# A change to a kernel

A Trainium2 kernel in raw Bass. Each change is traced through the code before it is run; then its result is given, and at the end why.

## The inputs

The reference program's inputs, by name, type and shape:

~~~text
L0_attn_x: float32 [32, 256, 128]
L0_attn_A: float32 [32, 32]
L0_attn_Bm: float32 [32, 32]
L0_attn_C: float32 [128, 32]
L0_attn_D: float32 [128]
L0_attn_W_in: float32 [32, 128]
L0_attn_b_in: float32 [32]
L0_ffn_gate_w: float32 [8, 128]
L0_ffn_gate_b: float32 [8]
L0_ffn_w1: float32 [8, 512, 128]
L0_ffn_b1: float32 [8, 512]
L0_ffn_w2: float32 [8, 128, 512]
L0_ffn_b2: float32 [8, 128]
L1_attn_Wqkv_w: float32 [3072, 128]
L1_attn_Wqkv_b: float32 [3072]
L1_attn_Wo_w: float32 [128, 1024]
L1_attn_Wo_b: float32 [128]
L1_attn_ghost: float32 [16]
L1_ffn_Wq: float32 [128, 128]
L1_ffn_bq: float32 [128]
L1_ffn_Wk: float32 [128, 128]
L1_ffn_bk: float32 [128]
L1_ffn_Wv: float32 [128, 128]
L1_ffn_bv: float32 [128]
L1_ffn_Wo: float32 [128, 128]
L1_ffn_bo: float32 [128]
L1_ffn_ln1_g: float32 [128]
L1_ffn_ln1_b: float32 [128]
L1_ffn_ln2_g: float32 [128]
L1_ffn_ln2_b: float32 [128]
L1_ffn_gate_w: float32 [128, 8]
L1_ffn_gate_b: float32 [8]
L1_ffn_W1: float32 [8, 128, 512]
L1_ffn_b1: float32 [8, 512]
L1_ffn_W2: float32 [8, 512, 128]
L1_ffn_b2: float32 [8, 128]
~~~

## The kernel

This version passes the check below. Parts that the changes do not touch are left out, as marked.

~~~python
from contextlib import ExitStack, contextmanager
import concourse.bass as bass
from concourse import mybir
ALU = mybir.AluOpType
ACT = mybir.ActivationFunctionType
F32 = mybir.dt.float32
BF16 = mybir.dt.bfloat16
I32 = mybir.dt.int32
AX_X = mybir.AxisListType.X
P = 128
BATCH, SEQ, D = 32, 256, 128
TOKENS = BATCH * SEQ
TILES = TOKENS // P
EXPERTS, HIDDEN = 8, 512
HC = HIDDEN // P
SLOTS = 256
EPS = 1e-5
CHUNKS = 4
CT = TILES // CHUNKS
N_STATE = 32
NEG = -1.0e30
NBUF = 4
def expert_tiles(assigned):
    n = assigned // SLOTS + EXPERTS - 1
    return -(-n // NBUF) * NBUF
class Chain:
    def __init__(self, eng, sem):
        self.eng, self.sem, self.n = eng, sem, 0
# ... lines 29 to 32 left out
def over(ap, n, axis):
    a = ap.unsqueeze(axis)
    shape = list(a.shape)
    shape[axis] = n
    return a.to_broadcast(shape)
# ... lines 38 to 41 left out
def clear(nc, t):
    nc.clear_and_free_semaphores(t["semaphores"])
    nc.all_engine_barrier()
    t["semaphores"] = []
def constants(nc, t):
    with semaphore(nc, t, "const_step") as step, nc.Block() as block:
        @block.gpsimd
        def _(pool):
# ... lines 50 to 60 left out
            link(nc.gpsimd.affine_select(out=t["future_k"][:], in_=t["zero_b"][:], compare_op=ALU.is_ge,
                                         fill=NEG, base=0, pattern=[[1, P]], channel_multiplier=-1))
            link(nc.gpsimd.iota(t["rank8"][:], pattern=[[-1, EXPERTS]], base=EXPERTS, channel_multiplier=0,
                                allow_small_or_imprecise_dtypes=True))
            n = t["tile_no"].shape[1]
# ... lines 66 to 72 stand in the diff
        self.step = sem(name + "_dve_step")
        self.centred, self.squared = sem(name + "_centred"), sem(name + "_squared")
        self.summed, self.rooted = sem(name + "_summed"), sem(name + "_rooted")
        self.sq = sb(name + "_sq", [P, CT, D], F32)
        self.mean = sb(name + "_mean", [P, CT], F32)
# ... lines 78 to 80 left out
    def vector(self, link, c, src, out):
# ... lines 82 to 84 left out
        nc.vector.tensor_tensor(out, src, over(self.mean[:], D, 2), ALU.subtract).then_inc(self.centred, 1)
        link.eng.wait_ge(self.squared, c + 1)
        nc.vector.tensor_reduce(self.var[:], self.sq[:], AX_X, ALU.add).then_inc(self.summed, 1)
# ... lines 88 to 90 left out
    def scalar(self, act, c, out, eps):
# ... lines 92 to 97 left out
        nc.scalar.activation(self.std[:], self.var[:], ACT.Sqrt, bias=eps, scale=1.0 / D).then_inc(self.rooted, 1)
# ... lines 99 to 104 left out
def route(nc, dve, link, t, r, n_assign, n_tiles, counted, ready):
    n = n_assign * TILES
    dve.wait_ge(counted, 1)
    flat = lambda x: x[:].rearrange("p t e -> p (t e)")
    ps = lambda x: x[:, 0:n_assign, :].rearrange("p b n -> p (b n)")
    link(nc.vector.tensor_copy(flat(r["total"]), ps(r["ps_total"])))
# ... lines 111 to 120 left out
    link(nc.vector.tensor_tensor_scan(r["last"][:], t["ones"][:, 0:EXPERTS], r["count"][:], 0.0,
                                      ALU.mult, ALU.add))
    link(nc.vector.tensor_tensor(r["base"][:], r["last"][:], r["count"][:], ALU.subtract))
    link(nc.vector.tensor_scalar(r["base"][:], r["base"][:], float(SLOTS), None, ALU.mult))
# ... lines 125 to 127 left out
    link(nc.vector.tensor_copy(r["slot"][:], r["slot_f"][:]))
    link(nc.vector.tensor_tensor(r["ended"][:], over(t["tile_no"][0:1, 0:n_tiles], EXPERTS, 2),
                                 over(r["last"][0:1, :], n_tiles, 1), ALU.is_ge))
# ... lines 131 to 133 left out
def route_counts(nc, pe, t, r, n_assign, counted):
# ... lines 135 to 138 left out
        last = nc.tensor.matmul(r["ps_total"][:, a, :], t["ones"][:], part, start=True, stop=True)
    last.then_inc(counted, 1)
def route_buffers(sb, pb, n_assign, n_tiles, keep, tag):
    n = n_assign * TILES
    return dict(
        keep,
        chosen=sb("chosen" + tag, [P, n, EXPERTS], F32), total=sb("total" + tag, [P, n, EXPERTS], F32),
        upto=sb("upto" + tag, [P, n, EXPERTS], F32), count=sb("count" + tag, [P, EXPERTS], F32),
        count_i=sb("count_i" + tag, [P, EXPERTS], I32), last=sb("last" + tag, [P, EXPERTS], F32),
        base=sb("base" + tag, [P, EXPERTS], F32), slot_f=sb("slot_f" + tag, [P, n], F32),
        ended=sb("ended" + tag, [1, n_tiles, EXPERTS], F32), expert_f=sb("expert_f" + tag, [1, n_tiles], F32),
        ps_rank=pb("ps_rank" + tag, [P, n_assign, 512], F32), ps_total=pb("ps_total" + tag, [P, n_assign, 512], F32))
def layer0_front(nc, t, d):
    with ExitStack() as ctx:
        def sb(name, shape, dt):
            return ctx.enter_context(nc.sbuf_tensor(name, shape, dt))
        def pb(name, shape, dt):
            return ctx.enter_context(nc.psum_tensor(name, shape, dt))
        def sem(name):
            return ctx.enter_context(semaphore(nc, t, name))
        x, xn, s = t["x"], t["xn"], t["s"]
# ... lines 160 to 171 left out
        h = sb("h", [P, 8, SEQ], F32)
        logits = sb("logits", [P, TILES, EXPERTS], F32)
# ... lines 174 to 184 stand in the diff
        step_done, h_ready = sem("step_done"), sem("h_ready")
        s_done, s_ready = sem("s_done"), sem("s_ready")
        g_done, g_ready = sem("g_done"), sem("g_ready")
        chosen_ready, counted, routed = sem("chosen_ready"), sem("counted"), sem("routed")
        dve_step = sem("dve_step")
        GROUPS = TILES // 4
        with nc.Block() as block:
            @block.sync
            def _(sp):
                for c in range(CHUNKS):
                    sp.dma_start(x[:, c * CT:(c + 1) * CT, :],
                                 d["x"].rearrange("(t p) d -> p t d", p=P)[:, c * CT:(c + 1) * CT, :])\
                      .then_inc(x_in[c], 16)
                sp.wait_ge(w_zero, 5)
                for g in range(4):
# ... lines 200 to 203 left out
                    sp.dma_start(cpad[q, g, :], d["CT"]).then_inc(w_in, 16)
                    sp.dma_start(b_in[q, :], d["b_in"]).then_inc(w_in, 16)
                sp.dma_start(win[:], d["W_inT"]).then_inc(w_in, 16)
# ... lines 207 to 232 stand in the diff
                for c in range(CHUNKS):
                    norm.scalar(act, c, xn[:, c * CT:(c + 1) * CT, :], t["eps"][:])
                    for g in range(4 * c, 4 * c + 4):
                        act.wait_ge(tr_done, g + 1)
                        nc.scalar.activation(xnT[:, g * 512:(g + 1) * 512], ps[:, g % 2, :],
                                             ACT.Copy).then_inc(xnT_ready, 1)
# ... lines 239 to 244 left out
                for c in range(4):
                    act.wait_ge(ub_done, c + 1)
                    nc.scalar.activation(hf[:, c * 512:(c + 1) * 512], ps[:, 4 + c % 2, :],
                                         ACT.Copy).then_inc(h0_ready, 1)
                for k in range(7):
                    act.wait_ge(sq_done, k + 1)
                    nc.scalar.activation(pw[:, k + 1, :], ps[:, k % 2, 0:P], ACT.Copy).then_inc(pw_ready, 1)
                    nc.scalar.activation(pwT[:, k + 1, :], ps[:, k % 2, P:2 * P], ACT.Copy).then_inc(pw_ready, 1)
# ... lines 253 to 259 left out
                        last = nc.tensor.transpose(ps[:, g % 2, i * P:(i + 1) * P], xn[:, 4 * g + i, :], t["ident"][:])
# ... lines 261 to 316 left out
            def _(dve):
                link = Chain(dve, dve_step)
                dve.wait_ge(w_zero, 5)
                for c in range(CHUNKS):
# ... lines 321 to 323 left out
                    nc.vector.tensor_copy(best[:, 0:1], t["eps"][:]).then_inc(xn_ready, 1)
                dve.wait_ge(w_in, W_ALL)
                for k in range(8):
                    d_ = 1 << k
                    for c in range(4):
# ... lines 329 to 334 left out
                        nc.vector.tensor_tensor(part, psv, part, ALU.add).then_inc(h_ready, 1)
                for q in range(GROUPS):
                    dve.wait_ge(s_done, q + 1)
                    nc.vector.tensor_tensor(s[:, 4 * q:4 * q + 4, :],
                                            ps[:, 4 + q % 2, :].rearrange("p (i d) -> p i d", d=D),
                                            over(d_bc[:], 4, 1), ALU.add).then_inc(s_ready, 1)
                for q in range(GROUPS):
                    dve.wait_ge(g_done, q + 1)
                    nc.vector.tensor_tensor(logits[:, 4 * q:4 * q + 4, :],
                                            ps[:, q % 2, :].rearrange("p (i d) -> p i d", d=P)[:, :, 0:EXPERTS],
                                            over(gb[:], 4, 1), ALU.add).then_inc(g_ready, 1)
                dve.wait_ge(g_ready, GROUPS)
                dve.wait_ge(xn_ready, CHUNKS)
                first_of(nc, link, r["chosen"][:], logits[:], best[:], r["total"][:], t["rank8"][:], TILES)
                nc.vector.tensor_copy(norm.mean[:, 0:1], t["eps"][:]).then_inc(chosen_ready, 1)
                route(nc, dve, link, t, r, 1, n_tiles, counted, routed)
def wait(eng, sem, value):
    if not isinstance(value, int) or value > 0:
        eng.wait_ge(sem, value)
def loaded(eng, sems, n, j, each=16):
    eng.wait_ge(sems[j], each * (n // NBUF + 1) if isinstance(n, int) else each // NBUF * (n - j) + each)
def experts(nc, t, d, tag, n_tiles, act_fn, expert):
    with ExitStack() as ctx:
        def sb(name, shape, dt):
            return ctx.enter_context(nc.sbuf_tensor(name + tag, shape, dt))
        def pb(name, shape, dt):
            return ctx.enter_context(nc.psum_tensor(name + tag, shape, dt))
        def sem(name):
            return ctx.enter_context(semaphore(nc, t, name + tag))
# ... lines 364 to 372 stand in the diff
        ps_x, ps_h, ps_y = (many(2, pb, n, s, F32) for n, s in (("ps_x", [P, 512]), ("ps_h", [P, 2, 512]),
                                                                ("ps_y", [P, 512])))
# ... lines 375 to 380 stand in the diff
            return not isinstance(n, int) or 0 <= n < n_tiles
        def loop(eng, step):
            for j in range(NBUF):
                step(j, j)
            with eng.Fori(1, groups - 1) as i:
                for j in range(NBUF):
                    step(NBUF * i + j, j)
            for j in range(NBUF):
                step(n_tiles - NBUF + j, j)
        with nc.Block() as block:
            @block.sync
            def _(sp):
                def load(n, j):
# ... lines 394 to 399 stand in the diff
                    wait(sp, y_ready, n - NBUF + 1)
                    sp.dma_start(w[j][:], d["w" + tag][bass.ds(e, 1)].rearrange("o p n -> p (o n)"))\
                      .then_inc(w_in[j], 16)
                for n in range(NBUF):
                    load(n, n)
                for j in range(NBUF):
                    load(NBUF + j, j)
                with sp.Fori(1, groups - 1) as i:
                    for j in range(NBUF):
# ... lines 409 to 421 stand in the diff
                    wait(act, down, n - 1)
                    loaded(act, w_in, n, j)
# ... lines 424 to 437 left out
            def _(dve):
                def turned(n, j):
                    dve.wait_ge(tr_done, n + 1)
                    wait(dve, up_b, n - 1)
                    nc.vector.tensor_copy(xT[j % 2][:], ps_x[j % 2][:, 0:SLOTS]).then_inc(xT_ready, 1)
                def hidden(n, j):
# ... lines 444 to 446 left out
                    for c in (2, 3):
                        ins = nc.vector.tensor_scalar(
                            hid[j % 2][:, c, :], ps_h[j % 2][:, 1, (c - 2) * SLOTS:(c - 1) * SLOTS],
                            w[j][:, B1 + c:B1 + c + 1], 0.0, ALU.add, ALU.max)
# ... lines 451 to 459 stand in the diff
                def step(n, j):
                    if exists(n + 2):
                        turned(n + 2, (j + 2) % NBUF)
# ... lines 463 to 469 left out
                loop(dve, step)
            @block.tensor
            def _(pe):
                def turn(n, j):
# ... lines 474 to 480 stand in the diff
                    loaded(pe, w_in, n, j)
                    for c in range(HC):
# ... lines 483 to 511 left out
def layer0_join(nc, t, d):
    with ExitStack() as ctx:
        def sb(name, shape, dt):
            return ctx.enter_context(nc.sbuf_tensor(name, shape, dt))
        def pb(name, shape, dt):
            return ctx.enter_context(nc.psum_tensor(name, shape, dt))
        def sem(name):
            return ctx.enter_context(semaphore(nc, t, name))
        x, xn, s = t["x"], t["xn"], t["s"]
# ... lines 521 to 524 left out
        got = [sem(f"got{c}") for c in range(CHUNKS)]
        gated, xn_ready = sem("gated"), sem("xn1_ready")
        tr_done, xnT_ready, xnT_out = sem("tr1_done"), sem("xnT1_ready"), [sem(f"xnT_out{i}") for i in range(4)]
        dve_step, x_out = sem("dve1_step"), sem("x_out")
        GROUPS = TILES // 4
# ... lines 530 to 543 stand in the diff
                for c in range(CHUNKS):
                    if c + 1 < CHUNKS:
                        silu(c + 1)
                    norm.scalar(act, c, xn[:, c * CT:(c + 1) * CT, :], t["eps"][:])
                    for q in range(4 * c, 4 * c + 4):
# ... lines 549 to 551 left out
                        nc.scalar.activation(xnT[:, q % 4, :], ps[:, q % 4, :], ACT.Copy).then_inc(xnT_ready, 1)
# ... lines 553 to 559 left out
                        last = nc.tensor.transpose(ps[:, q % 4, i * P:(i + 1) * P], xn[:, 4 * q + i, :], t["ident"][:])
                    last.then_inc(tr_done, 1)
            @block.sync
            def _(sp):
# ... lines 564 to 571 left out
                sp.wait_ge(x_out, 16 * CHUNKS)
            @block.vector
            def _(dve):
                link = Chain(dve, dve_step)
                for c in range(CHUNKS):
# ... lines 577 to 581 left out
                    nc.vector.tensor_copy(norm.mean[:, 0:1], t["eps"][:]).then_inc(xn_ready, 1)
# ... lines 583 to 594 left out
def by_fours(eng, count, step, last=4):
# ... lines 596 to 602 left out
def small_attention(nc, t, d):
    with ExitStack() as ctx:
        def sb(name, shape, dt):
            return ctx.enter_context(nc.sbuf_tensor("f_" + name, shape, dt))
        def pb(name, shape, dt):
            return ctx.enter_context(nc.psum_tensor("f_" + name, shape, dt))
        def sem(name):
            return ctx.enter_context(semaphore(nc, t, "f_" + name))
        def many(n, make, name, *more):
            return [make(f"{name}{b}", *more) for b in range(n)]
        H, T, N = HEADS_B, SEQ, BATCH
# ... lines 614 to 626 left out
        prob = many(2, sb, "prob", [P, 4, 2 * T], F32)
        o = many(2, sb, "o", [P, 4, T], F32)
        rec = sb("rec", [P, 2, H], F32)
        on = sb("on", [P, 2, D], F32)
        onT = sb("onT", [P, T], F32)
        ps_s, ps_t = (many(2, pb, n, [P, 2 * T], F32) for n in ("ps_s", "ps_t"))
# ... lines 633 to 639 left out
        st_done, exp_done, o_done, o_ready = sem("st_done"), sem("exp_done"), sem("o_done"), sem("o_ready")
        oT_done, rec_done, on_ready = sem("oT_done"), sem("rec_done"), sem("on_ready")
        back_done, onT_ready, z_done, z_ready = sem("back_done"), sem("onT_ready"), sem("z_done"), sem("z_ready")
        STACKED = 16 * 2 * len(PAIRS)
        W_ALL, FILLS = 16 * 8, 4 * 3 + 2 * 2
        def exists(m):
            return not isinstance(m, int) or 0 <= m < N
        def stages(m, j):
            return lambda k: (m + k, (j + k) % 4)
        with nc.Block() as block:
# ... lines 650 to 722 left out
            def _(act):
# ... lines 724 to 742 left out
                def turned(q, j):
                    act.wait_ge(mT_done, q + 1)
                    if exists(q - 4):
                        loaded(act, max_in, q - 4, j)
                    nc.scalar.activation(mT[j][:], ps_m[0:3 * H, 0:T], ACT.Copy).then_inc(mT_ready, 1)
# ... lines 748 to 775 left out
            def _(dve):
# ... lines 777 to 800 left out
                def divide(m, r):
                    rows = ps_r[:].rearrange("p (h c) -> p h c", c=32)
                    dve.wait_ge(oT_done, 2 * m + r + 1)
                    wait(dve, on_ready, 2 * m + r - 1)
                    nc.vector.reciprocal(rec[:, r, :], rows[:, :, 8]).then_inc(rec_done, 1)
                    dve.wait_ge(rec_done, 2 * m + r + 1)
                    wait(dve, back_done, m)
                    nc.vector.tensor_tensor(on[:, r, :].rearrange("p (h c) -> p h c", c=8), rows[:, :, 0:8],
                                            over(rec[:, r, :], 8, 2), ALU.mult).then_inc(on_ready, 1)
# ... lines 810 to 912 left out
                        last = nc.tensor.transpose(ps_m[:, r * P:(r + 1) * P], on[:, r, :], t["ident"][:])
# ... lines 914 to 967 left out
def layer1_route(nc, t, d):
    with ExitStack() as ctx:
        def sb(name, shape, dt):
            return ctx.enter_context(nc.sbuf_tensor(name, shape, dt))
        def pb(name, shape, dt):
            return ctx.enter_context(nc.psum_tensor(name, shape, dt))
        def sem(name):
            return ctx.enter_context(semaphore(nc, t, "r1_" + name))
        xn, s = t["xn"], t["s"]
# ... lines 977 to 979 left out
        prob = sb("prob1", [P, TILES, EXPERTS], F32)
        best, total = sb("best1", [P, TILES], F32), sb("total1s", [P, TILES], F32)
        norm = Norm(nc, sem, sb, "n2")
        ps = pb("ps_x1", [P, 2, 512], F32)
        n_tiles = expert_tiles(2 * TOKENS)
        r = route_buffers(sb, pb, 2, n_tiles, dict(slot=t["slot1"], expert=t["expert1"]), "1")
        ps_g = pb("ps_g1", [P, 2, 512], F32)
# ... lines 987 to 993 stand in the diff
            @block.sync
            def _(sp):
# ... lines 996 to 999 left out
                for c in range(CHUNKS):
                    sp.wait_ge(x1_ready, c + 1)
                    sp.dma_start(d["x1_rows"].rearrange("(t p) d -> p t d", p=P)[:, c * CT:(c + 1) * CT, :],
                                 xn[:, c * CT:(c + 1) * CT, :]).then_inc(x1_out, 16)
                sp.wait_ge(x1_out, 16 * CHUNKS)
# ... lines 1005 to 1015 stand in the diff
                    norm.scalar(act, c, s[:, c * CT:(c + 1) * CT, :], t["eps"][:])
                    for q in range(4 * c, 4 * c + 4):
# ... lines 1018 to 1020 left out
                        nc.scalar.activation(xT[:, q % 2, :], ps[:, q % 2, :], ACT.Copy).then_inc(xT_ready, 1)
                act.wait_ge(shifted, 1)
                nc.scalar.activation(prob[:], prob[:], ACT.Exp).then_inc(exp_ready, 1)
            @block.tensor
            def _(pe):
# ... lines 1026 to 1040 left out
                        last = nc.tensor.transpose(ps[:, q % 2, i * P:(i + 1) * P], xn[:, 4 * q + i, :], t["ident"][:])
# ... lines 1042 to 1045 left out
                pe.wait_ge(chosen_ready, 1)
                route_counts(nc, pe, t, r, 2, counted)
            @block.vector
            def _(dve):
# ... lines 1050 to 1069 left out
                nc.vector.tensor_tensor(prob[:], prob[:], over(best[:], EXPERTS, 2), ALU.subtract).then_inc(shifted, 1)
# ... lines 1071 to 1084 left out
                nc.vector.tensor_copy(best[:, 0:1], t["eps"][:]).then_inc(chosen_ready, 1)
                route(nc, dve, link, t, r, 2, n_tiles, counted, routed)
HEADS_A, DH_A = 16, 64
PAIRS_A = HEADS_A // 2
QKV = HEADS_A * DH_A
def causal_attention(nc, t, d):
    with ExitStack() as ctx:
        def sb(name, shape, dt):
            return ctx.enter_context(nc.sbuf_tensor("a_" + name, shape, dt))
        def pb(name, shape, dt):
            return ctx.enter_context(nc.psum_tensor("a_" + name, shape, dt))
        def sem(name):
            return ctx.enter_context(semaphore(nc, t, "a_" + name))
        def many(n, make, name, *more):
            return [make(f"{name}{b}", *more) for b in range(n)]
        T, N, HP = SEQ, BATCH, PAIRS_A
# ... lines 1101 to 1103 left out
        bq, bq_s, bk = sb("bq", [P, HP], F32), sb("bq_s", [P, HP], F32), sb("bk", [P, HP], F32)
        bv, bo = sb("bv", [P, QKV], F32), sb("bo", [P, D], F32)
        ghost = sb("ghost", [P, HEADS_A], F32)
        slab = many(2, sb, "slab", [P, T], F32)
# ... lines 1108 to 1114 stand in the diff
        ps_q, ps_t, ps_o = pb("ps_q", [P, 512], F32), pb("ps_t", [P, 2, 512], F32), pb("ps_o", [P, 512], F32)
        w_in, scaled_bias, slab_in = sem("w_in"), sem("scaled_bias"), many(2, sem, "slab_in")
        qk_done, qk_ready = sem("qk_done"), sem("qk_ready")
# ... lines 1118 to 1125 stand in the diff
            return not isinstance(m, int) or 0 <= m < N
        def ago(m, b, p, k):
            return (m, b, p - k) if p >= k else (m - 1, 1 - b, p - k + HP)
        def loop(eng, pair):
            def step(m, b, more):
                for p in range(HP):
                    pair(m, b, p)
            pipelined(eng, N, step)
            for p in range(OUT + 1):
                pair(N, 0, p)
# ... lines 1136 to 1141 left out
        with nc.Block() as block:
            @block.sync
            def _(sp):
                def load(q, b):
                    wait(sp, qk_done, HP * (q - 1))
                    sp.dma_start(slab[b][:], d["xnT"][:, bass.ds(q * T, T)]).then_inc(slab_in[b], 16)
# ... lines 1148 to 1155 left out
                    if more >= 2:
                        load(m + 2, b)
# ... lines 1158 to 1170 stand in the diff
                    act.wait_ge(qk_done, HP * m + p + 1)
                    wait(act, s_done, HP * m + p - 1)
# ... lines 1173 to 1175 left out
                def exps(m, b, p):
                    act.wait_ge(max_ready, HP * m + p + 1)
                    wait(act, t_done, HP * m + p - 3)
                    wait(act, totalled, HP * m + p - 1)
                    for h in range(2):
                        for q in range(2):
                            cols = slice(q * P, (2 * q + 1) * P)
                            last = nc.scalar.activation(prob[p % 4][:, h, cols], ps_s[p % 2][:, h, cols], ACT.Exp,
# ... lines 1184 to 1189 stand in the diff
                    nc.scalar.activation(o[b][:, p, :], ps_o[:, 0:T], ACT.Copy).then_inc(o_ready, 1)
                act.wait_ge(w_in, W_ALL)
                nc.scalar.activation(bq_s[:], bq[:], ACT.Copy, scale=SC).then_inc(scaled_bias, 1)
                act.wait_ge(scaled_bias, 1)
                queries_keys(0, 0, 0)
                def pair(m, b, p):
                    after, old = (m, b, p + 1) if p + 1 < HP else (m + 1, 1 - b, 0), ago(m, b, p, WEIGH)
                    if exists(after[0]):
# ... lines 1198 to 1203 stand in the diff
            @block.vector
            def _(dve):
                def values(m, b, n):
                    dve.wait_ge(v_done, 4 * m + n + 1)
                    wait(dve, o_done, HP * (m - 1) + 4 * (n // 2 + 1))
                    half, r = n // 2, n % 2
                    cols = slice(half * 512, (half + 1) * 512)
                    nc.vector.tensor_tensor(v[:, r, cols], ps_q[:], bv[:, cols], ALU.add).then_inc(v_ready, 1)
                def maxima(m, b, p):
                    dve.wait_ge(s_done, HP * m + p + 1)
                    wait(dve, exp_ready, HP * m + p - 1)
# ... lines 1215 to 1218 left out
                def invert(m, b, p):
                    dve.wait_ge(exp_ready, HP * m + p + 1)
                    wait(dve, rec_ready, HP * m + p)
# ... lines 1222 to 1233 stand in the diff
                                            ps_q[:, 0:2 * D].rearrange("p (r c) -> p r c", c=D),
                                            over(bo[:], 2, 1), ALU.add).then_inc(z_ready, 1)
# ... lines 1236 to 1253 left out
            def _(pe):
                def slab_wait(m, b):
                    pe.wait_ge(slab_in[b], 16 * ((m - b) // 2 + 1) if isinstance(m, int) else 8 * (m - b) + 16)
# ... lines 1257 to 1266 left out
                def scores(m, b, p):
                    pe.wait_ge(qk_ready, HP * m + p + 1)
                    wait(pe, exp_ready, HP * m + p - 1)
                    for h in range(2):
                        rows, out = slice(64 * h, 64 * h + 64), ps_s[p % 2]
                        for q in range(2):
                            nc.tensor.matmul(out[:, h, q * P:(2 * q + 1) * P], qT[p % 2][rows, q * P:(q + 1) * P],
                                             kT[p % 2][rows, 0:(q + 1) * P], start=True, stop=False)
                            last = nc.tensor.matmul(out[:, h, 2 * q * P:(2 * q + 1) * P], t["ident_b"][:],
                                                    t["future_q"][:], start=False, stop=True)
# ... lines 1277 to 1290 stand in the diff
                    for keys in range(2):
                        for h in range(2):
# ... lines 1293 to 1297 left out
                    last.then_inc(o_done, 1)
                def project_out(m, b):
                    pe.wait_ge(o_ready, HP * m + HP)
# ... lines 1301 to 1304 left out
                    last.then_inc(z_done, 1)
# ... lines 1306 to 1314 left out
                def pair(m, b, p):
                    after, before = (m, b, p + 1) if p + 1 < HP else (m + 1, 1 - b, 0), ago(m, b, p, 1)
                    if exists(m):
                        scores(m, b, p)
                    if exists(after[0]):
# ... lines 1320 to 1324 left out
                        if before[2] == OUT:
                            wait(pe, z_ready, m)
                        project(*after)
                    turned, weighed = ago(m, b, p, TURN), ago(m, b, p, WEIGH)
# ... lines 1329 to 1338 left out
                    if p == OUT and exists(m - 1):
                        if exists(after[0]):
                            pe.wait_ge(qk_ready, HP * m + p + 2)
                        project_out(m - 1, 1 - b)
                loop(pe, pair)
def layer1_join(nc, t, d):
    with ExitStack() as ctx:
        def sb(name, shape, dt):
            return ctx.enter_context(nc.sbuf_tensor(name, shape, dt))
        def sem(name):
            return ctx.enter_context(semaphore(nc, t, "j1_" + name))
# ... lines 1350 to 1354 left out
        w_in, x_in, x1_in = sem("w_in"), sem("x_in"), [sem("x1_in0"), sem("x1_in1")]
        got = [sem(f"got{c}") for c in range(CHUNKS)]
        inner, gated, done, out_done = sem("inner"), sem("gated"), sem("done"), sem("out_done")
        dve_step = sem("dve_step")
        def rows(name, c):
            return d[name].rearrange("(t p) d -> p t d", p=P)[:, c * CT:(c + 1) * CT, :]
        with nc.Block() as block:
            @block.sync
            def _(sp):
                for m, n in ((g2, "ln2_g"), (b2, "ln2_b")):
                    sp.dma_start(m[:], d[n].to_broadcast([P, D])).then_inc(w_in, 16)
                for c in range(CHUNKS):
                    sp.dma_start(x[:, c * CT:(c + 1) * CT, :], rows("x_rows", c)).then_inc(x_in, 16)
                for c in range(CHUNKS):
                    if c >= 2:
                        sp.wait_ge(inner, c - 1)
                    sp.dma_start(x1[:, c % 2, :, :], rows("x1_rows", c)).then_inc(x1_in[c % 2], 16)
                for c in range(CHUNKS):
                    sp.wait_ge(done, c + 1)
                    sp.dma_start(rows("out", c), x[:, c * CT:(c + 1) * CT, :]).then_inc(out_done, 16)
# ... lines 1375 to 1386 stand in the diff
                    part = y[0][:, c * CT:(c + 1) * CT, :]
                    norm.scalar(act, c, part, t["eps"][:])
# ... lines 1389 to 1391 left out
            def _(dve):
                link = Chain(dve, dve_step)
                dve.wait_ge(w_in, 32)
# ... lines 1395 to 1401 stand in the diff
                    link(nc.vector.tensor_tensor(y[0][:, q, :], y[0][:, q, :], y[1][:, q, :], ALU.add))
                    norm.vector(link, c, y[0][:, q, :], y[0][:, q, :])
                    link(nc.vector.tensor_tensor(y[0][:, q, :], y[0][:, q, :], over(g2[:], CT, 1), ALU.mult))
                    link(nc.vector.tensor_tensor(y[0][:, q, :], y[0][:, q, :], over(b2[:], CT, 1), ALU.add))
                    dve.wait_ge(x1_in[c % 2], 16 * (c // 2 + 1))
                    nc.vector.tensor_tensor(y[0][:, q, :], y[0][:, q, :], x1[:, c % 2, :, :], ALU.add).then_inc(inner, 1)
                    dve.wait_ge(gated, c + 1)
                    link(nc.vector.tensor_tensor(y[0][:, q, :], y[0][:, q, :], s[:, q, :], ALU.mult))
                    nc.vector.tensor_tensor(x[:, q, :], x[:, q, :], y[0][:, q, :], ALU.add).then_inc(done, 1)
def shared(sb):
    return dict(
        semaphores=[], ident=sb("ident", [P, P], F32), ident_b=sb("ident_b", [P, P], BF16), ones=sb("ones", [P, P], F32),
# ... lines 1414 to 1430 stand in the diff
    with ExitStack() as ctx:
        def sb(name, shape, dt):
# ... lines 1433 to 1440 stand in the diff
                experts(nc, t, d, "0", expert_tiles(TOKENS), ACT.Relu, t["expert0"])
                layer0_join(nc, t, d)
# ... lines 1443 to 1450 stand in the diff
    import numpy as np
    def experts_pack(w1T, w2T, b1, b2):
# ... lines 1453 to 1494 left out
~~~

## The check

Each version is built for the chip and then run in the instruction-level simulator with its race detector on. The run must end, and the outputs must be finite and agree with the reference within bounds. A version can fail by a data race, a semaphore race, a deadlock, NaN or inf, wrong values, a read of memory that it has not written, or a refusal by the build. The simulator fills memory that was never written with NaN and refuses most reads of bytes that still belong to an earlier tile.

## Change 1, to the kernel above

~~~diff
--- before.py
+++ after.py
@@ -66,7 +66,6 @@
             link(nc.gpsimd.iota(t["tile_no"][:], pattern=[[1, n]], base=0, channel_multiplier=0,
                                 allow_small_or_imprecise_dtypes=True))
             link(nc.gpsimd.memset(t["eps"][:], EPS))
-            link(nc.gpsimd.memset(t["zeros"][:], 0.0))
 class Norm:
     def __init__(self, nc, sem, sb, name):
         self.nc = nc
@@ -174,11 +173,15 @@
         best = sb("best", [P, TILES], F32)
         norm = Norm(nc, sem, sb, "n0")
         ps = pb("ps", [P, 6, 512], F32)
+        PAD = 8
+        pad = [sb(f"pad{b}", [P, PAD, D + 1], F32) for b in range(2)]
+        pads = [(name, q, rows + q * P) for name, rows in (("rows0", TOKENS), ("rows1", 2 * TOKENS))
+                for q in range(0, 2 * expert_tiles(rows), PAD)]
         n_tiles = expert_tiles(TOKENS)
         r = route_buffers(sb, pb, 1, n_tiles, dict(slot=t["slot0"], expert=t["expert0"]), "0")
         x_in = [sem(f"x_in{c}") for c in range(CHUNKS)]
         w_in, w_zero = sem("w_in"), sem("w_zero")
-        zeroed, scattered = sem("zeroed"), sem("scattered")
+        placed, pad_made, padded, scattered = sem("placed"), sem("pad_made"), sem("padded"), sem("scattered")
         xn_ready, tr_done, xnT_ready = sem("xn_ready"), sem("tr_done"), sem("xnT_ready")
         u_done, u_ready, ub_done, h0_ready = sem("u_done"), sem("u_ready"), sem("ub_done"), sem("h0_ready")
         sq_done, pw_ready = sem("sq_done"), sem("pw_ready")
@@ -207,26 +210,33 @@
                 sp.dma_start(gw[:, 0:EXPERTS], d["gate0T"]).then_inc(w_in, 16)
                 sp.dma_start(gb[:], d["gate0_b"].to_broadcast([P, EXPERTS])).then_inc(w_in, 16)
                 sp.dma_start(d_bc[:], d["D"].to_broadcast([P, D])).then_inc(w_in, 16)
-                n = 0
-                for name, tiles in (("rows0", n_tiles), ("rows1", expert_tiles(2 * TOKENS))):
-                    out = d[name].rearrange("(q p) d -> p q d", p=P)
-                    for q in range(0, 2 * tiles, 4):
-                        sp.dma_start(out[:, q:q + 4, :],
-                                     t["zeros"][:].rearrange("p (q d) -> p q d", d=D)).then_inc(zeroed, 16)
-                        n += 16
-                t["n_zeroed"] = n
-                sp.wait_ge(zeroed, n)
+                for n, (name, q, place) in enumerate(pads):
+                    sp.wait_ge(pad_made, n + 1)
+                    sp.dma_start(d[name].rearrange("(q p) d -> p q d", p=P)[:, q:q + PAD, :], pad[n % 2][:])\
+                      .then_inc(padded, 16)
+                sp.wait_ge(padded, 16 * len(pads))
             W_ALL = 16 * 24
             @block.gpsimd
             def _(pool):
                 for m in (bd, bdT, cpad, gw):
                     nc.gpsimd.memset(m[:], 0.0).then_inc(w_zero, 1)
                 nc.gpsimd.memset(norm.mean[:], 0.0).then_inc(w_zero, 1)
+                nc.gpsimd.iota(t["row"][:, :, D], pattern=[[P, TILES]], base=0, channel_multiplier=1,
+                               allow_small_or_imprecise_dtypes=True)\
+                    .then_inc(placed, 1)
+                for b in range(2):
+                    nc.gpsimd.memset(pad[b][:], 0.0).then_inc(placed, 1)
+                pool.wait_ge(placed, 3)
+                for n, (name, q, place) in enumerate(pads):
+                    if n >= 2:
+                        pool.wait_ge(padded, 16 * (n - 1))
+                    nc.gpsimd.iota(pad[n % 2][:, :, D], pattern=[[P, PAD]], base=place, channel_multiplier=1,
+                                   allow_small_or_imprecise_dtypes=True).then_inc(pad_made, 1)
                 pool.wait_ge(routed, 1)
-                pool.wait_ge(zeroed, t["n_zeroed"])
+                pool.wait_ge(padded, 16 * len(pads))
                 for i in range(TILES):
                     pool.indirect_dma_start(d["rows0"], bass.IndirectOffsetOnAxis(t["slot0"][:, i:i + 1], 0),
-                                            xn[:, i, :], None).then_inc(scattered, 16)
+                                            t["row"][:, i, :], None).then_inc(scattered, 16)
                 pool.wait_ge(scattered, 16 * TILES)
             @block.scalar
             def _(act):
@@ -364,9 +374,11 @@
         def many(n, make, name, *more):
             return [make(f"{name}{b}_", *more) for b in range(n)]
         rows, outs = d["rows" + tag], d["outs" + tag]
+        ROW = D + 1
         B1, B2 = 2 * HIDDEN, 2 * HIDDEN + HC
         w = many(NBUF, sb, "w", [P, B2 + D], F32)
-        xr = many(NBUF, sb, "xr", [P, 2, D], F32)
+        xr = many(NBUF, sb, "xr", [P, 2, ROW], F32)
+        places = many(NBUF, sb, "places", [P, 2], I32)
         y = many(NBUF, sb, "y", [P, 2, D], F32)
         xT = many(2, sb, "xT", [P, SLOTS], F32)
         hid = many(2, sb, "hid", [P, HC, SLOTS], F32)
@@ -375,6 +387,7 @@
         w_in, x_in, stored = many(NBUF, sem, "w_in"), many(NBUF, sem, "x_in"), many(NBUF, sem, "stored")
         tr_done, xT_ready, up_a, up_b = sem("tr_done"), sem("xT_ready"), sem("up_a"), sem("up_b")
         hid_a, hid_b, down, y_ready = sem("hid_a"), sem("hid_b"), sem("down"), sem("y_ready")
+        places_ready = sem("places_ready")
         relu = act_fn == ACT.Relu
         groups = n_tiles // NBUF
         def exists(n):
@@ -394,6 +407,7 @@
                     if not exists(n):
                         return
                     wait(sp, tr_done, n - NBUF + 1)
+                    wait(sp, places_ready, n - NBUF + 1)
                     sp.dma_start(xr[j][:], rows.rearrange("(n r p) d -> n p r d", p=P, r=2)[bass.ds(n, 1)]
                                  .rearrange("o p r d -> p (o r) d")).then_inc(x_in[j], 16)
                     e = sp.value_load(expert[0:1, bass.ds(n, 1)], min_val=0, max_val=EXPERTS - 1)
@@ -409,13 +423,24 @@
                         load(NBUF * i + NBUF + j, j)
             @block.gpsimd
             def _(pool):
+                def place(n, j):
+                    loaded(pool, x_in, n, j)
+                    if exists(n - NBUF):
+                        loaded(pool, stored, n - NBUF, j, 32)
+                    rows_places = xr[j][:, :, D]
+                    nc.gpsimd.tensor_tensor(places[j][:], rows_places, rows_places, ALU.max).then_inc(places_ready, 1)
                 def store(n, j):
+                    pool.wait_ge(places_ready, n + 1)
                     pool.wait_ge(y_ready, n + 1)
-                    pool.dma_start(outs.rearrange("(n r p) d -> n p r d", p=P, r=2)[bass.ds(n, 1)]
-                                   .rearrange("o p r d -> p (o r) d"), y[j][:]).then_inc(stored[j], 16)
+                    if exists(n + 1):
+                        place(n + 1, (j + 1) % NBUF)
+                    for r in range(2):
+                        pool.indirect_dma_start(outs, bass.IndirectOffsetOnAxis(places[j][:, r:r + 1], 0),
+                                                y[j][:, r, :], None).then_inc(stored[j], 16)
+                place(0, 0)
                 loop(pool, store)
                 for j in range(NBUF):
-                    pool.wait_ge(stored[j], 16 * groups)
+                    pool.wait_ge(stored[j], 32 * groups)
             @block.scalar
             def _(act):
                 def hidden(n, j):
@@ -451,9 +476,8 @@
                     ins.then_inc(hid_b, 1)
                 def output(n, j):
                     dve.wait_ge(down, n + 1)
-                    before = n - NBUF
-                    if not isinstance(n, int) or before >= 0:
-                        loaded(dve, stored, before, j)
+                    if exists(n - NBUF):
+                        loaded(dve, stored, n - NBUF, j, 32)
                     loaded(dve, w_in, n, j)
                     nc.vector.tensor_tensor(y[j][:], ps_y[j % 2][:, 0:2 * D].rearrange("p (r d) -> p r d", d=D),
                                             over(w[j][:, B2:B2 + D], 2, 1), ALU.add).then_inc(y_ready, 1)
@@ -474,7 +498,7 @@
                     loaded(pe, x_in, n, j)
                     wait(pe, xT_ready, n - 1)
                     for r in range(2):
-                        last = nc.tensor.transpose(ps_x[j % 2][:, r * P:(r + 1) * P], xr[j][:, r, :], t["ident"][:])
+                        last = nc.tensor.transpose(ps_x[j % 2][:, r * P:(r + 1) * P], xr[j][:, r, 0:D], t["ident"][:])
                     last.then_inc(tr_done, 1)
                 def up(n, j):
                     pe.wait_ge(xT_ready, n + 1)
@@ -530,14 +554,14 @@
         with nc.Block() as block:
             @block.gpsimd
             def _(pool):
-                for i in range(TILES):
-                    pool.indirect_dma_start(g[:, i, :], None, d["outs0"],
-                                            bass.IndirectOffsetOnAxis(t["slot0"][:, i:i + 1], 0))\
-                        .then_inc(got[i // CT], 16)
+                for c in range(CHUNKS):
+                    pool.dma_start(g[:, c * CT:(c + 1) * CT, :],
+                                   d["outs0"][0:TOKENS, :].rearrange("(t p) d -> p t d", p=P)[:, c * CT:(c + 1) * CT, :])\
+                        .then_inc(got[c], 16)
             @block.scalar
             def _(act):
                 def silu(c):
-                    act.wait_ge(got[c], 16 * CT)
+                    act.wait_ge(got[c], 16)
                     nc.scalar.activation(g[:, c * CT:(c + 1) * CT, :], g[:, c * CT:(c + 1) * CT, :],
                                          ACT.Silu).then_inc(gated, 1)
                 silu(0)
@@ -987,7 +1011,7 @@
         w_in, w_zero, x1_ready, x1_out = sem("w_in"), sem("w_zero"), sem("x1_ready"), sem("x1_out")
         tr_done, xT_ready, g_done, g_ready = sem("tr_done"), sem("xT_ready"), sem("g_done"), sem("g_ready")
         shifted, exp_ready = sem("shifted"), sem("exp_ready")
-        chosen_ready, counted, routed, scattered = sem("chosen"), sem("counted"), sem("routed"), sem("scattered")
+        chosen_ready, counted, routed = sem("chosen"), sem("counted"), sem("routed")
         dve_step = sem("dve_step")
         GROUPS = TILES // 4
         with nc.Block() as block:
@@ -1005,11 +1029,6 @@
             @block.gpsimd
             def _(pool):
                 nc.gpsimd.memset(gw[:], 0.0).then_inc(w_zero, 1)
-                pool.wait_ge(routed, 1)
-                for i in range(2 * TILES):
-                    pool.indirect_dma_start(d["rows1"], bass.IndirectOffsetOnAxis(t["slot1"][:, i:i + 1], 0),
-                                            xn[:, i % TILES, :], None).then_inc(scattered, 16)
-                pool.wait_ge(scattered, 16 * 2 * TILES)
             @block.scalar
             def _(act):
                 for c in range(CHUNKS):
@@ -1108,7 +1127,7 @@
         qT, kT = many(2, sb, "qT", [P, T], F32), many(2, sb, "kT", [P, T], F32)
         v = sb("v", [P, 2, QKV], F32)
         nmax, sums = many(2, sb, "nmax", [P, 2, 2], F32), many(2, sb, "sums", [P, 2, 2], F32)
-        total, rec = sb("total", [P, 2, 2], F32), many(2, sb, "rec", [P, 2, 2], F32)
+        total, rec = sb("total", [P, 2, 2], F32), sb("rec", [P, 2, 2], F32)
         prob, probT = many(4, sb, "prob", [P, 2, 3 * P], F32), many(2, sb, "probT", [P, 2, 3 * P], F32)
         o = many(2, sb, "o", [P, HP, T], F32)
         ps_s = many(2, pb, "ps_s", [P, 2, 512], F32)
@@ -1118,8 +1137,9 @@
         v_done, v_ready = sem("v_done"), sem("v_ready")
         s_done, max_ready, exp_ready = sem("s_done"), sem("max_ready"), sem("exp_ready")
         totalled, rec_ready, divided = sem("totalled"), sem("rec_ready"), sem("divided")
-        t_done, probT_ready, o_done, o_ready = sem("t_done"), sem("probT_ready"), sem("o_done"), sem("o_ready")
-        z_done, z_ready = sem("z_done"), sem("z_ready")
+        t_done, o_done, o_ready = sem("t_done"), sem("o_done"), sem("o_ready")
+        probT_act, probT_dve = sem("probT_act"), sem("probT_dve")
+        z_done, z_ready, scattered, placed = sem("z_done"), sem("z_ready"), sem("scattered"), sem("placed")
         W_ALL = 16 * 7
         TURN, WEIGH, OUT = 2, 3, 4
         def exists(m):
@@ -1158,13 +1178,17 @@
                 pipelined(sp, N, step)
             @block.gpsimd
             def _(pool):
-                def divide(m, b, p):
-                    pool.wait_ge(rec_ready, HP * m + p + 1)
-                    for q in range(2):
-                        cols = prob[p % 4][:, :, q * P:(2 * q + 1) * P]
-                        last = nc.gpsimd.tensor_tensor(cols, cols, over(rec[p % 2][:, q, :], (q + 1) * P, 2), ALU.mult)
-                    last.then_inc(divided, 1)
-                loop(pool, lambda m, b, p: divide(m, b, p) if exists(m) else None)
+                for a in range(2):
+                    if a:
+                        pool.wait_ge(scattered, 16 * TILES)
+                        nc.gpsimd.iota(t["row"][:, :, D], pattern=[[P, TILES]], base=TOKENS, channel_multiplier=1,
+                                       allow_small_or_imprecise_dtypes=True).then_inc(placed, 1)
+                        pool.wait_ge(placed, 1)
+                    for i in range(TILES):
+                        slot = t["slot1"][:, a * TILES + i:a * TILES + i + 1]
+                        pool.indirect_dma_start(d["rows1"], bass.IndirectOffsetOnAxis(slot, 0), t["row"][:, i, :], None)\
+                            .then_inc(scattered, 16)
+                pool.wait_ge(scattered, 32 * TILES)
             @block.scalar
             def _(act):
                 def queries_keys(m, b, p):
@@ -1184,6 +1208,10 @@
                                                         bias=nmax[p % 2][:, q, h:h + 1],
                                                         accum_out=sums[p % 2][:, q, h:h + 1])
                     last.then_inc(exp_ready, 1)
+                def turned(m, b, p):
+                    act.wait_ge(t_done, HP * m + p + 1)
+                    wait(act, o_done, HP * m + p - 1)
+                    nc.scalar.activation(probT[p % 2][:, 1, :], ps_t[:, 1, 0:3 * P], ACT.Copy).then_inc(probT_act, 1)
                 def take(m, b, p):
                     act.wait_ge(o_done, HP * m + p + 1)
                     wait(act, z_done, m - 1)
@@ -1198,6 +1226,9 @@
                         queries_keys(*after)
                     if exists(m):
                         exps(m, b, p)
+                    turn = ago(m, b, p, TURN)
+                    if exists(turn[0]):
+                        turned(*turn)
                     if exists(old[0]):
                         take(*old)
                 loop(act, pair)
@@ -1222,12 +1253,17 @@
                     nc.vector.tensor_tensor(total[:], sums[p % 2][:], over(ghost[:, 2 * p:2 * p + 2], 2, 1),
                                             ALU.add).then_inc(totalled, 1)
                     dve.wait_ge(totalled, HP * m + p + 1)
-                    wait(dve, divided, HP * m + p - 1)
-                    nc.vector.reciprocal(rec[p % 2][:], total[:]).then_inc(rec_ready, 1)
+                    wait(dve, divided, HP * m + p)
+                    nc.vector.reciprocal(rec[:], total[:]).then_inc(rec_ready, 1)
+                    dve.wait_ge(rec_ready, HP * m + p + 1)
+                    for q in range(2):
+                        cols = prob[p % 4][:, :, q * P:(2 * q + 1) * P]
+                        last = nc.vector.tensor_tensor(cols, cols, over(rec[:, q, :], (q + 1) * P, 2), ALU.mult)
+                    last.then_inc(divided, 1)
                 def turned(m, b, p):
                     dve.wait_ge(t_done, HP * m + p + 1)
                     wait(dve, o_done, HP * m + p - 1)
-                    nc.vector.tensor_copy(probT[p % 2][:], ps_t[:, :, 0:3 * P]).then_inc(probT_ready, 1)
+                    nc.vector.tensor_copy(probT[p % 2][:, 0, :], ps_t[:, 0, 0:3 * P]).then_inc(probT_dve, 1)
                 def output(m):
                     dve.wait_ge(z_done, m + 1)
                     nc.vector.tensor_tensor(t["s"][:, bass.ds(2 * m, 2), :],
@@ -1277,14 +1313,16 @@
                     last.then_inc(s_done, 1)
                 def turn(m, b, p):
                     pe.wait_ge(divided, HP * m + p + 1)
-                    wait(pe, probT_ready, HP * m + p)
+                    wait(pe, probT_act, HP * m + p)
+                    wait(pe, probT_dve, HP * m + p)
                     for h in range(2):
                         for n in range(3):
                             cols = slice(n * P, (n + 1) * P)
                             last = nc.tensor.transpose(ps_t[:, h, cols], prob[p % 4][:, h, cols], t["ident"][:])
                     last.then_inc(t_done, 1)
                 def weigh(m, b, p):
-                    pe.wait_ge(probT_ready, HP * m + p + 1)
+                    pe.wait_ge(probT_act, HP * m + p + 1)
+                    pe.wait_ge(probT_dve, HP * m + p + 1)
                     if p % 4 == 0:
                         pe.wait_ge(v_ready, 4 * m + 2 + p // 2)
                     wait(pe, o_ready, HP * m + p)
@@ -1375,12 +1413,12 @@
                 sp.wait_ge(out_done, 16 * CHUNKS)
             @block.gpsimd
             def _(pool):
-                for i in range(TILES):
+                for c in range(CHUNKS):
                     for a in range(2):
-                        n = a * TILES + i
-                        pool.indirect_dma_start(y[a][:, i, :], None, d["outs1"],
-                                                bass.IndirectOffsetOnAxis(t["slot1"][:, n:n + 1], 0))\
-                            .then_inc(got[i // CT], 16)
+                        pool.dma_start(y[a][:, c * CT:(c + 1) * CT, :],
+                                       d["outs1"][a * TOKENS:(a + 1) * TOKENS, :]
+                                       .rearrange("(t p) d -> p t d", p=P)[:, c * CT:(c + 1) * CT, :])\
+                            .then_inc(got[c], 16)
             @block.scalar
             def _(act):
                 for c in range(CHUNKS):
@@ -1395,7 +1433,7 @@
                 dve.wait_ge(x_in, 16 * CHUNKS)
                 for c in range(CHUNKS):
                     q = slice(c * CT, (c + 1) * CT)
-                    dve.wait_ge(got[c], 32 * CT)
+                    dve.wait_ge(got[c], 32)
                     for a in range(2):
                         weight = t["weight1"][:, a * TILES + c * CT:a * TILES + (c + 1) * CT]
                         link(nc.vector.tensor_tensor(y[a][:, q, :], y[a][:, q, :], over(weight, D, 2), ALU.mult))
@@ -1414,17 +1452,17 @@
         before=sb("before", [P, P], F32), zero_b=sb("zero_b", [P, P], BF16),
         future_q=sb("future_q", [P, P], BF16), future_k=sb("future_k", [P, P], BF16),
         rank8=sb("rank8", [P, EXPERTS], F32), tile_no=sb("tile_no", [1, expert_tiles(2 * TOKENS)], F32),
-        eps=sb("eps", [P, 1], F32), zeros=sb("zeros", [P, 4 * D], F32),
+        eps=sb("eps", [P, 1], F32),
         slot0=sb("slot0", [P, TILES], I32), expert0=sb("expert0", [1, expert_tiles(TOKENS)], I32),
         slot1=sb("slot1", [P, 2 * TILES], I32), expert1=sb("expert1", [1, expert_tiles(2 * TOKENS)], I32),
         weight1=sb("weight1", [P, 2 * TILES], F32), s=sb("s", [P, TILES, D], F32))
 def program(nc, d):
     def dram(name, *shape):
         d[name] = nc.dram_tensor("scratch_" + name, shape, F32, kind="Internal").ap()
-    dram("rows0", expert_tiles(TOKENS) * SLOTS, D)
-    dram("outs0", expert_tiles(TOKENS) * SLOTS, D)
-    dram("rows1", expert_tiles(2 * TOKENS) * SLOTS, D)
-    dram("outs1", expert_tiles(2 * TOKENS) * SLOTS, D)
+    for tag, rows in (("0", TOKENS), ("1", 2 * TOKENS)):
+        slots = expert_tiles(rows) * SLOTS
+        dram("rows" + tag, slots, D + 1)
+        dram("outs" + tag, rows + slots, D)
     dram("xnT", D, TOKENS)
     dram("x_rows", TOKENS, D)
     dram("x1_rows", TOKENS, D)
@@ -1433,8 +1471,8 @@
             return ctx.enter_context(nc.sbuf_tensor(name, shape, dt))
         t = shared(sb)
         constants(nc, t)
-        with nc.sbuf_tensor("xn", [P, TILES, D], F32) as xn:
-            t["xn"] = xn
+        with nc.sbuf_tensor("row", [P, TILES, D + 1], F32) as row:
+            t["row"], t["xn"] = row, row[:, :, 0:D]
             with nc.sbuf_tensor("x", [P, TILES, D], F32) as x:
                 t["x"] = x
                 layer0_front(nc, t, d)
@@ -1443,8 +1481,8 @@
                 clear(nc, t)
             small_attention(nc, t, d)
             layer1_route(nc, t, d)
-        causal_attention(nc, t, d)
-        clear(nc, t)
+            causal_attention(nc, t, d)
+            clear(nc, t)
         experts(nc, t, d, "1", expert_tiles(2 * TOKENS), ACT.Gelu, t["expert1"])
         layer1_join(nc, t, d)
 def layout(i):
~~~

### Trace

1. The hunks, in order.
- `constants`: the `zeros` memset goes.
- `layer0_front` declarations: two `pad` buffers [128, 8, 129], the list `pads`, and semaphores `placed`, `pad_made`, `padded` instead of `zeroed`.
- `layer0_front` sync and gpsimd: pad blocks with a place column are written to `rows0`/`rows1`, and 129-wide rows are scattered.
- `experts`: `xr` widens to 129, `places` [128, 2] I32 is added, and each store becomes two indirect scatters with `stored[j]` worth 32 per tile. `xr[j][:, r, 0:D]` is the transpose operand.
- `layer0_join`: four plain loads replace the gathers, and `got[c]` reaches 16.
- `layer1_route`: the scatter is removed.
- `causal_attention`: gpsimd scatters, the division moves to DVE, `rec` is single, and the `probT` copy is split between ACT and DVE.
- `layer1_join`: plain loads, with `got[c]` at 32.
- Storage: `zeros` gone, DRAM shapes changed, and `row` holds `xn` as a view and lives through `causal_attention`.

2. Pad list. `expert_tiles(8192)` is 32+7=39, rounded to 40, so q runs 0..72 by 8: 10 blocks. `expert_tiles(16384)` is 71, rounded to 72, so q runs 0..136: 18 blocks. `len(pads)` is 28. Block k of a table covers slots (q+k)·128+p and gets place rows+(q+k)·128+p. The largest is 16384+18431=34815, which is exact in fp32 and inside `outs1`, of 16384+18432=34816 rows. The places are distinct. Bounds close.

3. First writes of the pads. `placed` counts the `row` iota and two memsets, and `pool.wait_ge(placed, 3)` comes before any pad iota. The first 128 columns of each pad stay zero and only column D is rewritten. SP waits `pad_made` n+1 before reading `pad[n % 2]`. The read after write is ordered.

4. Reuse of a pad buffer. Does the wait before the third iota prove that DMA 0 has finished? The pool code is `if n >= 2: pool.wait_ge(padded, 16 * (n - 1))`. By hand:
- n=0: iota into `pad[0]`, `pad_made`=1, and SP issues DMA 0.
- n=1: no wait, iota into `pad[1]`, `pad_made`=2. SP's only condition is `sp.wait_ge(pad_made, n + 1)`, so it issues DMA 1 while DMA 0 may be in flight.
- n=2: pool waits `padded` >= 16, then writes `pad[0]`, the source of DMA 0.

Both DMAs do `.then_inc(padded, 16)` on the same semaphore. Each has 128 partitions outermost, so up to 16 engines post increments separately.

5. Does the shared SP queue order these increments? The Trainium skill's DMA page says that completion is not FIFO per issuing engine, that the 16 engines finish independently, and that two DMAs in flight on one semaphore can fill a wait before the earlier one has landed. Eight engines may have finished both DMAs while eight have finished neither: 8·2=16. The wait passes with half of `pad[0]` still unread by DMA 0. No line makes SP wait for DMA 0 before issuing DMA 1; `sp.wait_ge(padded, 16 * len(pads))` stands only after the loop.

6. Middle and last trips. At n=14 the wait is 208, meaning DMAs 0..12, but DMA 13 has already been allowed by `pad_made`=14 and adds to the count. At n=27 the wait is 416 while DMA 26 may be in flight. Each of the 26 partial waits can be met by mixed increments. The final waits for 448 are sound, since all 28 increments are needed. Elsewhere two-slot traffic uses a semaphore per slot, as in `x1_in[c % 2]` and `slab_in[b]`. The same ambiguity also leaves the iota write to `pad[n % 2]` unordered with DMA n-2's read.

7. `experts`, place and store. `place(0, 0)` waits `x_in[0]` >= 16. Store n waits `places_ready` n+1, places n+1, then scatters. Symbolic case n=4i+3: `place(4i+4, 0)` waits `x_in[0]` at 4·(4i+4)+16=16(i+2), and `stored[0]` for 4i at 8·4i+32=32(i+1). Both are right. The two DMAs of a tile share `stored[j]`, but every wait takes the full 32 and the next pair on that semaphore follows `place`. The final count is 32·groups. It closes.

8. Deadlock in `experts`? `load(n)` waits `places_ready` n-3, given by `place(n-4)` inside `store(n-5)`, which needs `y_ready` n-4. That tile's data came from earlier loads. There is no cycle. The max on GpSimd reads and writes SBUF only, and `places` is complete before the DMA reads it through `places_ready`.

9. Reads of outs. Every token has a real row with its place below TOKENS (2·TOKENS for layer 1), so `outs0[0:TOKENS]` and `outs1[a * TOKENS:...]` are fully written. `got[c]` at 16 and at 32 are totals of all its DMAs. Closed.

10. `causal_attention` scatter. At a=1 the wait for 16·64 comes before any second-half DMA is issued, so it is a full total. The iota on column D then follows completed reads, and `placed` is waited. `row` is alive because the call moved inside its scope. Space totals depend on omitted allocations and cannot be formed.

11. Division and turn. DVE waits `rec_ready` before multiplying, and `divided` of the previous pair before rewriting `rec`. ACT reads `ps_t[:, 1]`, DVE `ps_t[:, 0]`: each h is one 2 KiB bank, so the banks are separate. PE waits both `probT_act` and `probT_dve` before rewriting `ps_t` and before weighing. ACT `turned` runs at pair p for p-2, the pair where PE turns p-2, and weigh of p-3 needs only copies from pair p-1. No cycle appears.

12. Weighing. The remaining hunks close on printed lines; omitted uses of `xn` as a strided view cannot be judged. The fault met first is in `layer0_front`: the partial waits on `padded` can be satisfied by increments of two DMAs in flight. The resulting overwrite of a pad is its consequence. The forecast is that the race detector reports a semaphore race on `padded`, from the wait at n=2.

Verdict before the run: it fails with a semaphore race (chance of passing: 8 in 100).

### Result

The version was refused by the build.

~~~text
AssertionError: tensor_tensor on nc.gpsimd: an integer max needs in0, in1 and out of one dtype, got dt.float32, dt.float32 and dt.int32 (neuron-cc: NCC_EBIR028 "Integer TensorTensor operation max requires matching dtypes for all operands"); convert first, or use nc.vector.tensor_tensor
  line 1479, in program: experts(nc, t, d, "0", expert_tiles(TOKENS), ACT.Relu, t["expert0"])
  line 424, in experts: @block.gpsimd
  line 440, in _: place(0, 0)
  line 431, in place: nc.gpsimd.tensor_tensor(places[j][:], rows_places, rows_places, ALU.max).then_inc(places_ready, 1)
~~~

## Trying a fix

The build refuses an integer `max` on `nc.gpsimd` whose operands differ: in0 and in1 are float32, out is int32. In `place`, both inputs are `rows_places`, column `D` of the F32 tile `xr[j]`, and out is the new I32 tile `places[j]`. `place(0, 0)` is the first call, so building stops in `experts` for layer 0. The change's `ALU.max` line set it off, used only to convert. A repair needs a converting copy on the same queue, keeping `places_ready`; `tensor_copy` does that, as for `slot` in `route`. No other printed GpSimd `tensor_tensor` remains. The build stopped before steps 4 to 6 could be tested. Their hazard stands in the code, so the patch also gives each pad buffer its own `padded` semaphore.

~~~diff
--- before.py
+++ after.py
@@ -182,5 +182,6 @@
         x_in = [sem(f"x_in{c}") for c in range(CHUNKS)]
         w_in, w_zero = sem("w_in"), sem("w_zero")
-        placed, pad_made, padded, scattered = sem("placed"), sem("pad_made"), sem("padded"), sem("scattered")
+        placed, pad_made, scattered = sem("placed"), sem("pad_made"), sem("scattered")
+        padded = [sem(f"padded{b}") for b in range(2)]
         xn_ready, tr_done, xnT_ready = sem("xn_ready"), sem("tr_done"), sem("xnT_ready")
         u_done, u_ready, ub_done, h0_ready = sem("u_done"), sem("u_ready"), sem("ub_done"), sem("h0_ready")
@@ -214,6 +215,7 @@
                     sp.wait_ge(pad_made, n + 1)
                     sp.dma_start(d[name].rearrange("(q p) d -> p q d", p=P)[:, q:q + PAD, :], pad[n % 2][:])\
-                      .then_inc(padded, 16)
-                sp.wait_ge(padded, 16 * len(pads))
+                      .then_inc(padded[n % 2], 16)
+                for b in range(2):
+                    sp.wait_ge(padded[b], 16 * (len(pads) // 2))
             W_ALL = 16 * 24
             @block.gpsimd
@@ -230,9 +232,10 @@
                 for n, (name, q, place) in enumerate(pads):
                     if n >= 2:
-                        pool.wait_ge(padded, 16 * (n - 1))
+                        pool.wait_ge(padded[n % 2], 16 * (n // 2))
                     nc.gpsimd.iota(pad[n % 2][:, :, D], pattern=[[P, PAD]], base=place, channel_multiplier=1,
                                    allow_small_or_imprecise_dtypes=True).then_inc(pad_made, 1)
                 pool.wait_ge(routed, 1)
-                pool.wait_ge(padded, 16 * len(pads))
+                for b in range(2):
+                    pool.wait_ge(padded[b], 16 * (len(pads) // 2))
                 for i in range(TILES):
                     pool.indirect_dma_start(d["rows0"], bass.IndirectOffsetOnAxis(t["slot0"][:, i:i + 1], 0),
@@ -429,5 +432,5 @@
                         loaded(pool, stored, n - NBUF, j, 32)
                     rows_places = xr[j][:, :, D]
-                    nc.gpsimd.tensor_tensor(places[j][:], rows_places, rows_places, ALU.max).then_inc(places_ready, 1)
+                    nc.gpsimd.tensor_copy(places[j][:], rows_places).then_inc(places_ready, 1)
                 def store(n, j):
                     pool.wait_ge(places_ready, n + 1)
~~~

A copy carries no integer `max`, and places up to 34815 convert exactly. With 28 pads each buffer has 14 DMAs, so the final waits are 224; the third iota waits 16 on `padded[0]`, which only DMA 0 can have raised by then. One more semaphore is needed. The remaining risk lies in parts the build had not reached: left-out uses of the strided `xn`, space in `causal_attention` with `row` alive, and the moved division. A pass is likelier than not. Chance of passing: 77 in 100.

The patched version passed the check.

The run confirms that the patched version builds and passes; it was not run on a chip. The converting copy cures the dtype fault and gives up no part of the change. It did not have to stand on the Pool queue, as the text before the run says a repair must: the message itself also offers `nc.vector.tensor_tensor`. Splitting `padded` keeps both pad buffers in use at once, and each partial wait now counts one buffer's DMAs. No run tested that split alone, so no run shows whether the check needs it; the reason for it is the reading in steps 4 to 6.

## Why change 1 failed

Before the change, the Pool queue in `experts` stored each `y[j]` by a plain DMA and converted nothing, and the Pool multiplications in `causal_attention` were F32 throughout.

On a chip. The build refuses this version, so no program exists and nothing reaches a chip.

The trace in hindsight. Step 8 missed the fault. It passed the line with "The max on GpSimd reads and writes SBUF only", which checks the memory and not the dtypes. Step 1 had noted `places` as I32, and `xr` is printed as F32, so the mixed operands were visible. That the build rejects this mix for max is stated by the message; the Trainium skill's GPSIMD page names one integer dtype for the exact add.

Steps 4 to 6 describe a second hazard: two DMAs in flight on `padded` with partial waits. It holds by reading: the increments of DMA 1 are ordered neither after the wait at n=2 nor, across engines, after all those of DMA 0. The DMA page supports it, but the failing build never reached a simulation, and the patched version, which has one semaphore per buffer, passed. No run shows whether the race detector would have reported it.

Step 2's count of 28 blocks and step 7's values recount correctly. Step 12 ranked a simulator race first, though any refusal by the build comes before it.

To carry over. When a change adds a GpSimd `tensor_tensor` with an integer input or output, write down the dtype of in0, in1 and out before tracing its semaphores; as the message puts it, an integer max needs all three of one dtype.
